# A change to a kernel

A Trainium2 kernel in raw Bass. Each change is traced through the code before it is run; then its result is given, and at the end why.

## The inputs

From the reference program:

~~~python
kernel_name = 'mk_gnn_preln_d1_gnn_r64_739004'
_drawn_inputs = setup_inputs
def setup_inputs(seed: int=0):
    np.random.seed(seed)
    _w = jnp.asarray
    def _rec_inputs():
        import jax
        import jax.numpy as jnp
        _gk = jax.random.key(seed)
        x = -0.000202 + 1 * jax.random.normal(jax.random.fold_in(_gk, 1), (100000, 128), jnp.float32)
        _s = jax.random.randint(jax.random.fold_in(_gk, 2), (25000,), 0, 100000, jnp.int32)
        _d = jax.random.randint(jax.random.fold_in(_gk, 3), (25000,), 0, 100000, jnp.int32)
        _loop = jnp.arange(100000, dtype=jnp.int32)
        src = jnp.concatenate([_s, _d, _loop])
        dst = jnp.concatenate([_d, _s, _loop])
        _o = jnp.argsort(dst, stable=True)
        src = src[_o]
        dst = dst[_o]
        return (x, src, dst)
    x, src, dst = _rec_inputs()
    def _L0_gnn_setup():
        import jax, jax.numpy as jnp
        import numpy as np
        N_NODES = 50000
        N_EDGES = 12500
        D_IN, D_HID, D_OUT = (128, 256, 128)
        key = jax.random.key(seed)
        ks = jax.random.split(key, 12)
        s = lambda k, fi, fo: jax.random.normal(k, (fi, fo), jnp.float32) * (1.0 / np.sqrt(fi))
        return {'features': jax.random.normal(ks[0], (N_NODES, D_IN), jnp.float32), 'ws0': s(ks[1], D_IN, D_HID), 'wn0': s(ks[2], D_IN, D_HID), 'b0': jnp.zeros((D_HID,), jnp.float32), 'ws1': s(ks[3], D_HID, D_HID), 'wn1': s(ks[4], D_HID, D_HID), 'b1': jnp.zeros((D_HID,), jnp.float32), 'ws2': s(ks[5], D_HID, D_OUT), 'wn2': s(ks[6], D_HID, D_OUT), 'b2': jnp.zeros((D_OUT,), jnp.float32), 'src': jax.random.randint(ks[7], (N_EDGES,), 0, N_NODES, jnp.int32), 'dst': jax.random.randint(ks[8], (N_EDGES,), 0, N_NODES, jnp.int32)}
    _L0_gnn_all = _L0_gnn_setup()
    _L0_gnn_in = {k: v for k, v in _L0_gnn_all.items() if k in ('ws0', 'wn0', 'b0', 'ws1', 'wn1', 'b1', 'ws2', 'wn2', 'b2')}
    del _L0_gnn_all
    return {'x': x, 'src': src, 'dst': dst, 'L0_gnn_ws0': _L0_gnn_in['ws0'], 'L0_gnn_wn0': _L0_gnn_in['wn0'], 'L0_gnn_b0': _L0_gnn_in['b0'], 'L0_gnn_ws1': _L0_gnn_in['ws1'], 'L0_gnn_wn1': _L0_gnn_in['wn1'], 'L0_gnn_b1': _L0_gnn_in['b1'], 'L0_gnn_ws2': _L0_gnn_in['ws2'], 'L0_gnn_wn2': _L0_gnn_in['wn2'], 'L0_gnn_b2': _L0_gnn_in['b2']}
def setup_inputs(seed=0):
    import zlib
    import numpy as np
    out = dict(_drawn_inputs(seed))
    spreads = {'L0_gnn_b0': (0.0, 0.1), 'L0_gnn_b1': (0.0, 0.1), 'L0_gnn_b2': (0.0, 0.1)}
    factors = {}
    for name, (base, spread) in spreads.items():
        noise = np.random.default_rng([zlib.crc32(name.encode()), seed]).standard_normal(out[name].shape)
        drawn = base * np.exp(spread * noise) if base else spread * noise
        out[name] = jnp.asarray(drawn.astype(out[name].dtype))
    for name, factor in factors.items():
        out[name] = (out[name] * factor).astype(out[name].dtype)
    return out
~~~

## The kernel

This version passes the check below. Parts that the changes do not touch are left out, as marked.

~~~python
import concourse.bass as bass
from concourse import mybir
from contextlib import ExitStack
FP32 = mybir.dt.float32
FP32R = mybir.dt.float32r
I32 = mybir.dt.int32
ALU = mybir.AluOpType
ACT = mybir.ActivationFunctionType
AX = mybir.AxisListType
P = 128
N_NODES = 100000
N_EDGES = 150000
D = 128
H = 256
PAIR = 2 * P
SLOTS = 4
# ... lines 17 to 24 stand in the diff
N_ROWS = NODE_TILES * P
N_PAD = 3 * TRIPLES * P
GROUP = 4 * P
GROUPS = N_ROWS // GROUP
ROW = 60
ROWS = N_EDGES // ROW
WIN = 300
SHARED_FROM = SHARED * TRIPLES
SHARED_CHUNK = SHARED_FROM // TP
SHARED_CHUNKS = CHUNKS - SHARED_CHUNK
EP = 125
# ... lines 36 to 46 stand in the diff
        self.n = use * slots + slot if not looped or slot else use * slots
        self.half = slot % 2
    def back(self, lag):
        at = self.slot - lag
        rounds = at // self.slots
# ... lines 52 to 56 left out
def peeled(step, first, last, total, slots=SLOTS):
    for n in range(first, last):
        step(Step(n // slots, n % slots, total, False, slots))
def looped(eng, step, first_use, last_use, total, slots=SLOTS):
    with eng.Fori(first_use, last_use) as i:
        for slot in range(slots):
            step(Step(i, slot, total, True, slots))
def pipeline(eng, step, total, lag, rounds=2, slots=SLOTS):
    assert lag < rounds * slots and total % slots == 0
    peeled(step, 0, rounds * slots, total, slots)
    looped(eng, step, rounds, total // slots, total, slots)
    peeled(step, total, total + lag, total, slots)
def build(nc, x, src, dst, dst_starts, windows, ws0, wn0, b0, ws1, wn1, b1, ws2, wn2, b2, out):
    p_dram = nc.dram_tensor("p_rows", [N_ROWS, H], FP32).ap()
    q_dram = nc.dram_tensor("q_rows", [N_ROWS, H], FP32).ap()
    z_dram = nc.dram_tensor("z_rows", [N_ROWS, D], FP32).ap()
    h0_sums = nc.dram_tensor("h0_sums", [N_ROWS, D], FP32).ap()
    p_sums = nc.dram_tensor("p_sums", [N_ROWS, H], FP32).ap()
    z_sums = nc.dram_tensor("z_sums", [N_ROWS, D], FP32).ap()
    y_dram = nc.dram_tensor("y_rows", [N_PAD, D], FP32).ap()
# ... lines 77 to 79 left out
    with ExitStack() as ctx:
        def sb(name, shape, dt=FP32):
            return ctx.enter_context(nc.sbuf_tensor(name, shape, dt))
        def sem(name):
            return ctx.enter_context(nc.semaphore(name))
# ... lines 85 to 90 left out
        ident = sb("ident", [P, P])
# ... lines 92 to 100 left out
        slot_index = sb("slot_index", [P, TILES], I32)
        slot_node = sb("slot_node", [P, TILES])
# ... lines 103 to 105 left out
        fast = sb("fast", [P, 1])
        general_flag = sb("general_flag", [1, 1], I32)
        layer_mem = sb("layer_mem", [P, LAYER_MEM])
        taken = [0]
        def part(a, b):
            at = taken[0]
# ... lines 112 to 117 left out
        WIDE = CHUNKS * WIN
# ... lines 119 to 129 left out
        win_mem = sb("win_mem", [P, CHUNKS * 2 * WIN], I32)
        win = win_mem[0:TP, :].rearrange("p (c e w) -> p c e w", c=CHUNKS, e=2)
        win_dst, win_src = win[:, :, 0, :], win[:, :, 1, :]
        wf_loop, wf_own, wf_next, wf_rank, wf_apart = (wide_part(i) for i in range(1, 6))
        wf_key_mem = sb("wf_key_mem", [P, GE_MEM])
        wf_key = wf_key_mem[0:TP, 0:WIDE].rearrange("p (c w) -> p c w", c=CHUNKS)
        loop_count = sb("loop_count", [TP, 1])
        nodes_in = sb("nodes_in", [TP, CHUNKS])
        nodes_total = sb("nodes_total", [TP, 1])
        keys = sb("keys", [TP, CHUNKS, P])
        keys_t = sb("keys_t", [P, TILES])
        empty_t = sb("empty_t", [P, TILES])
        key_i = sb("key_i", [P, TILES], I32)
        node_i = sb("node_i", [P, TILES], I32)
# ... lines 144 to 152 stand in the diff
        stored_rows = [sb(f"stored_rows{i}", [P, 2 * H]) for i in range(SLOTS)]
# ... lines 154 to 194 left out
        def ge_part(rows, width):
            at = ge_taken[0]
# ... lines 197 to 221 left out
        ps_agg, ps_turn = (ctx.enter_context(nc.psum_tensor(f"ps_{k}", [P, 512], FP32)) for k in ("agg", "turn"))
        ps_hid = [ctx.enter_context(nc.psum_tensor(f"ps_hid{i}", [P, 512], FP32)) for i in range(2)]
        ps_out = [ctx.enter_context(nc.psum_tensor(f"ps_out{i}", [P, 1024], FP32)) for i in range(2)]
        row_sums = [ps_agg[:, :], ps_turn[:, :], ps_hid[0][:, :], ps_hid[1][:, :]]
        l1_turn = [ps_out[0][:, i * 512:(i + 1) * 512] for i in range(2)]
# ... lines 227 to 232 stand in the diff
        dst_loaded, starts_loaded, counted = sem("dst_loaded"), sem("starts_loaded"), sem("counted")
# ... lines 234 to 241 stand in the diff
        padding_stored = sem("padding_stored")
# ... lines 243 to 272 left out
                    self.degree_done = sem("degree_done")
# ... lines 274 to 297 left out
        ge_nodes_set, ge_nodes_off = sem("ge_nodes_set"), sem("ge_nodes_off")
# ... lines 299 to 305 left out
        def all_stored(eng, stored, per_slot):
            for one in stored:
                eng.wait_ge(one, per_slot * 16)
        SLOT_USES = PAIRS // SLOTS
        TRIPLE_USES = TRIPLES // SLOTS
        CHUNK_ORDER = [c for one in zip(range(ACT_CHUNKS, CHUNKS), range(ACT_CHUNKS)) for c in one]
# ... lines 312 to 317 stand in the diff
            sp.dma_start(starts_b, dst_starts.rearrange("(a n) -> a n", a=1).to_broadcast([TP, ROWS])
# ... lines 319 to 328 left out
            sp.dma_start(weights[:, W2:W2 + 2, 0:D], wn2.rearrange("(k p) n -> p k n", p=P)).then_inc(w_loaded, 16)
            sp.dma_start(weights[:, W2:W2 + 2, D:2 * D], ws2.rearrange("(k p) n -> p k n", p=P)).then_inc(w_loaded, 16)
# ... lines 331 to 334 left out
            sp.dma_start(y_dram[N_ROWS:N_PAD, :].rearrange("(j p) f -> p j f", p=P),
                         ones[:, :].rearrange("p (a f) -> p a f", a=1).to_broadcast([P, 3 * TRIPLES - NODE_TILES, D])
                         ).then_inc(padding_stored, 16)
            def general(pass_no):
# ... lines 339 to 344 stand in the diff
                                     zero_rows[:, 0:NODE_TILES]).then_inc(ge_zeroed, 16)
# ... lines 346 to 348 left out
                    with sp.Fori(0, GROUPS) as i:
# ... lines 350 to 353 left out
                        sp.sem_inc(sp_may_load, 1)
                    sp.sem_inc(ge_cleared, 1)
                    if pass_no > 0:
                        rows, added = [None, (q_dram, p_sums), (y_dram, z_sums)][pass_no]
# ... lines 358 to 419 left out
        def _(pool):
# ... lines 421 to 426 left out
            for q in range(2):
                pool.memset(h_nbr[q][:, :, D:D + 2], 1.0).then_inc(nbr_cleared, 1)
            pool.memset(inv_degree[:, NODE_TILES:TILES], 1.0).then_inc(nbr_cleared, 1)
# ... lines 430 to 436 left out
            last_row = pool.snap(limit)
# ... lines 438 to 443 stand in the diff
                pool.wait_ge(ge_cleared, pass_no + 1)
                with_degree = pass_no == 0
                puts = 2 if with_degree else 1
                with pool.Fori(0, EW) as i:
                    pool.wait_ge(ge_index, i + (pass_no * EW + 1))
                    pool.sem_inc(pool_may_go, 1)
# ... lines 450 to 470 left out
                    pool.sem_inc(pool_may_go, 1)
                if pass_no == 0:
                    pool.wait_ge(ge_index_set, 1)
# ... lines 474 to 480 stand in the diff
                            pool.wait_ge(L0.gathered[first.slot], first.use * 32)
                        pool.tensor_copy(gather_at[first.slot][:, 0:2], slot_index[:, bass.ds(first.n * 2, 2)]
                                         ).then_inc(L0.index_copied, 1)
                    s = first.back(1)
                    if s.live():
                        if s.has(SLOTS):
                            pool.wait_ge(L0.normed, s.back(SLOTS).n + 1)
                        pool.wait_ge(L0.index_copied, s.n + 1)
                        pool.sem_inc(pool_may_go, 1)
                        for j in range(2):
                            pool.indirect_dma_start(raw[s.slot][0:rows, 2 + j, :], None, table,
                                                    bass.IndirectOffsetOnAxis(gather_at[s.slot][0:rows, j:j + 1], axis=0),
                                                    bounds_check=last_row, oob_is_err=False
                                                    ).then_inc(L0.gathered[s.slot], 16)
                    t, u = first.back(2), first.back(3)
                    if t.live():
                        pool.wait_ge(L0.moments_ready, t.n + 1)
                        pool.tensor_tensor(minus_mean[t.half][:, :], moments[t.half][:, :, 0], minus_ones[:, :], ALU.mult
                                           ).then_inc(L0.mean_turned, 1)
                        pool.wait_ge(L0.mean_turned, t.n + 1)
                        pool.wait_ge(L0.rstd_ready, t.n + 1)
                        if t.has(2):
                            pool.wait_ge(L0.normed, t.back(2).n + 1)
                        pool.tensor_tensor(shift[t.half][:, :], minus_mean[t.half][:, :], rstd[t.half][:, :], ALU.mult
                                           ).then_inc(L0.shift_ready, 1)
                    if u.live():
                        two = bass.ds(u.n * 2, 2)
# ... lines 508 to 514 stand in the diff
                        pool.wait_ge(freed, s.back(SLOTS).n + 1)
                    pool.wait_ge(layer.index_copied, s.n + 1)
                    pool.sem_inc(pool_may_go, 1)
# ... lines 518 to 523 left out
            def triple_gathers(s):
# ... lines 525 to 527 left out
                pool.sem_inc(pool_may_go, 1)
                for j in range(SHARED):
                    pool.indirect_dma_start(triple_rows_in[s.slot][:, j, :], None, z_dram,
                                            bass.IndirectOffsetOnAxis(gather_at[s.slot][:, j:j + 1], axis=0),
                                            bounds_check=last_row, oob_is_err=False
                                            ).then_inc(L2.gathered[s.slot], 16)
            pool.wait_ge(flag_set, 1)
# ... lines 535 to 543 stand in the diff
            all_stored(pool, L0.stored, 2 * SLOT_USES)
            general(1)
            gathers(L1, p_dram, nbr, L1.summed, H)
# ... lines 547 to 550 left out
        def _(act):
# ... lines 552 to 554 left out
            for c in range(ACT_CHUNKS):
                if c:
                    act.wait_ge(counted, c)
                act.activation(scratch_act, starts_b, ACT.Sign, scale=-1.0, bias=from_first[:, c:c + 1],
                               accum_out=below[:, c:c + 1]).then_inc(counted, 1)
            act.wait_ge(w_loaded, 16 * 7)
            act.activation(w_hi[:, :, :], weights[:, :, :], ACT.Copy).then_inc(w_hi_ready, 1)
            act.wait_ge(win_gathered, 16 * CHUNKS)
            act.wait_ge(counted, ACT_CHUNKS)
# ... lines 564 to 567 left out
            for c in range(CHUNKS):
                act.activation(wf_rank[:, c, :], win_dst[:, c, :], ACT.Identity, bias=tile_base[:, c:c + 1]
# ... lines 570 to 577 stand in the diff
                if not s.live():
                    return
                act.wait_ge(layer.gathered[s.slot], (s.use + 1) * 32)
# ... lines 581 to 584 left out
            def layer0(general):
                def step(first):
# ... lines 587 to 698 left out
        def _(dve):
# ... lines 700 to 713 left out
            def own_step(ins):
                done[0] += 1
                ins.then_inc(prep, 1)
                dve.wait_ge(prep, done[0])
# ... lines 718 to 746 left out
            dve.wait_ge(win_gathered, 16 * CHUNKS)
            dve.wait_ge(counted, ACT_CHUNKS)
# ... lines 749 to 752 left out
            dve.wait_ge(ranked, CHUNKS)
            own_step(dve.scalar_tensor_tensor(wf_own, wf_apart, P / 2, wf_own, op0=ALU.is_lt, op1=ALU.mult))
            own_step(dve.tensor_tensor(wf_loop, wf_own, wf_next, ALU.mult))
            dve.sem_inc(loops_found, 1)
# ... lines 757 to 824 stand in the diff
                    with_degree = pass_no == 0
# ... lines 826 to 875 left out
                    if pass_no > 0:
                        with dve.Fori(0, NODE_TILES) as i:
# ... lines 878 to 881 left out
                            if pass_no == 1:
                                made.then_inc(ge_q_made, 1)
                                dve.tensor_scalar(ge_alone[:, :], ge_base[:, bass.ds(i, 1)], 0.0, None,
                                                  op0=ALU.is_equal).then_inc(ge_q_made, 1)
# ... lines 886 to 890 left out
                    if pass_no == 1:
                        dve.memset(slot_node[:, :], -float(SENTINEL)).then_inc(ge_nodes_off, 1)
# ... lines 893 to 904 stand in the diff
                if s.has(SLOTS):
                    dve.wait_ge(L1.gathered[s.slot], s.use * 32)
                dve.tensor_copy(gather_at[s.slot][:, 0:2], slot_index[:, bass.ds(s.n * 2, 2)]
# ... lines 908 to 917 left out
            def means(layer, s, width, added):
# ... lines 919 to 921 left out
                for j in range(2):
                    last = dve.scalar_tensor_tensor(agg[s.half][:, j, 0:width],
                                                    row_sums[s.slot][:, j * H:j * H + width],
                                                    inv_degree[:, bass.ds(s.n * 2 + j, 1)],
                                                    added[:, j, 0:width], op0=ALU.mult, op1=ALU.add)
                last.then_inc(layer.agg_ready, 1)
            general(0)
            def layer0(first):
                t = first.back(1)
                if t.live():
                    dve.wait_ge(L0.own_loaded[t.slot], (t.use + 1) * 16)
                    dve.wait_ge(L0.gathered[t.slot], (t.use + 1) * 32)
# ... lines 934 to 964 left out
                if s.live():
                    dve.wait_ge(L0.summed, s.n + 1)
                    if s.has(2):
                        dve.wait_ge(L0.turned, s.back(2).n + 1)
                    two = bass.ds(s.n * 2, 2)
                    rows = ps_agg[:, :].rearrange("p (j f) -> p j f", j=2)
                    dve.scalar_tensor_tensor(degree[s.half][:, :], rows[:, :, D], fast[:, :], base_degree[:, two],
                                             op0=ALU.mult, op1=ALU.add).then_inc(L0.degree_done, 1)
                    dve.scalar_tensor_tensor(agg[s.half][:, :, 0:D], h_own[s.half][:, :, :], fast[:, :],
                                             rows[:, :, 0:D], op0=ALU.mult, op1=ALU.add).then_inc(L0.own_added, 1)
                    dve.wait_ge(L0.degree_done, s.n + 1)
                    dve.reciprocal(inv_degree[:, two], degree[s.half][:, :]).then_inc(L0.recip_done, 1)
                if t.live():
                    dve.wait_ge(L0.p_ready, t.n + 1)
                    dve.wait_ge(L0.scale_ready, t.n + 1)
                    for j in range(2):
                        last = dve.scalar_tensor_tensor(q_out[t.slot][:, j, :], p_out[t.slot][:, j, :],
# ... lines 982 to 993 left out
                if t.live():
# ... lines 995 to 997 left out
                    dve.tensor_tensor(hid_lo[t.half][:, :, :], h1[t.half][:, :, :],
# ... lines 999 to 1005 stand in the diff
                nbr_lo_part(L1, first.back(4), L1_SPLIT, H)
# ... lines 1007 to 1017 left out
                if t.live():
# ... lines 1019 to 1021 left out
                    for j in range(2):
                        last = dve.scalar_tensor_tensor(y_out[t.slot][:, j, :], z_out[t.slot][:, j, :],
# ... lines 1024 to 1032 left out
            def layer2(first):
# ... lines 1034 to 1039 left out
                if s.live():
# ... lines 1041 to 1047 left out
                    for j in range(3):
                        last = dve.scalar_tensor_tensor(y_plus_sums[s.half][:, j, :],
# ... lines 1050 to 1054 left out
                if t.live():
                    dve.wait_ge(L2.x_added, t.n + 1)
                    dve.wait_ge(L2.y_added, t.n + 1)
                    if t.has(SLOTS):
                        dve.wait_ge(L2.stored[t.slot], t.use * 16)
                    dve.tensor_tensor(triple_out[t.slot], x_plus_b2[t.half], y_plus_sums[t.half],
                                      ALU.add).then_inc(L2.rows_ready, 1)
            dve.tensor_copy(b2_held, b2_rows[:, :]).then_inc(L2.b2_put, 1)
            dve.wait_ge(L2.b2_put, 1)
            pipeline(dve, layer2, TRIPLES, 6, rounds=3)
# ... lines 1065 to 1085 stand in the diff
                    with_degree = pass_no == 0
                    fetches = 3 if with_degree else 2
                    first = pass_no * EW
                    with pe.Fori(0, EW) as i:
                        pe.wait_ge(ge_spread, i + (first + 1))
                        nc.tensor.matmul(ps_hid[1][0:EP, 0:EP], ge_dst_b[:, :], ident[0:EP, 0:EP],
                                         is_transpose=True, start=True, stop=True).then_inc(ge_turned, 1)
# ... lines 1093 to 1100 left out
            pe.wait_ge(flag_set, 1)
            pe.wait_ge(nbr_cleared, SLOTS + 3)
            general(0)
            def product(o, pairs):
                terms = [t for (a_hi, a_lo), (b_hi, b_lo) in pairs
                         for t in ((a_hi, b_hi), (a_hi, b_lo), (a_lo, b_hi))]
                for n, (a, b) in enumerate(terms):
                    ins = nc.tensor.matmul(o, a, b, start=n == 0, stop=n == len(terms) - 1)
                return ins
            def layer0(s):
                t = s.back(4)
                if t.live():
                    pe.wait_ge(L0.lo_ready, t.n + 1)
                    if t.has(2):
                        pe.wait_ge(L0.h1_made, t.back(2).n + 1)
                    for m in range(2):
                        out_features = slice(m * P, (m + 1) * P)
                        last = product(ps_hid[t.half][:, m * PAIR:(m + 1) * PAIR],
                                       [((w_hi[:, W0 + k, out_features], w_lo[:, W0 + k, out_features]),
                                         (cat_hi[t.half][:, k, :], cat_lo[t.half][:, k, :])) for k in range(2)])
                    last.then_inc(L0.hid_done, 1)
                t = s.back(2)
                if t.live():
                    pe.wait_ge(L0.selected, t.n + 1)
                    pe.wait_ge(L0.normed, t.n + 1)
                    if t.has(1):
                        pe.wait_ge(L0.degree_done, t.back(1).n + 1)
                        pe.wait_ge(L0.own_added, t.back(1).n + 1)
                    for j in range(2):
                        last = nc.tensor.matmul(ps_agg[:, j * H:j * H + D + 2], select[t.half][:, j, :].bitcast(FP32),
                                                h_nbr[t.half][:, j, :], start=True, stop=True)
                    last.then_inc(L0.summed, 1)
                t = s.back(3)
                if t.live():
                    pe.wait_ge(L0.agg_ready, t.n + 1)
                    if t.has(1):
                        pe.wait_ge(L0.lo_ready, t.back(1).n + 1)
                    for j in range(2):
                        for k, rows in enumerate((h_own[t.half], agg[t.half])):
                            at = k * PAIR + j * P
                            last = nc.tensor.matmul(ps_turn[:, at:at + P], rows[:, j, 0:D], ident[:, :],
                                                    is_transpose=True, start=True, stop=True)
                    last.then_inc(L0.turned, 1)
                t = s.back(5)
                if t.live():
                    pe.wait_ge(L0.h1_lo_ready, t.n + 1)
                    if t.has(2):
                        pe.wait_ge(L0.rows_ready, t.back(2).n + 1)
                    for j in range(2):
                        nodes = slice(j * P, (j + 1) * P)
                        last = product(ps_out[t.half][:, j * 2 * H:(j + 1) * 2 * H], [
                            ((hid_hi[t.half][:, m, nodes], hid_lo[t.half][:, m, nodes]),
# ... lines 1153 to 1159 stand in the diff
                    pe.wait_ge(L1.nbr_split, s.n + 1)
                    pe.wait_ge(L1.gathered[s.slot], (s.use + 1) * 32)
# ... lines 1162 to 1187 left out
                if t.live():
# ... lines 1189 to 1191 left out
                    for m in range(2):
                        for j in range(2):
                            at = m * PAIR + j * P
# ... lines 1195 to 1244 left out
~~~

## The check

Each version is built for the chip and then run in the instruction-level simulator with its race detector on. The run must end, and the outputs must be finite and agree with the reference within bounds. A version can fail by a data race, a semaphore race, a deadlock, NaN or inf, wrong values, a read of memory that it has not written, or a refusal by the build. The simulator fills memory that was never written with NaN and refuses most reads of bytes that still belong to an earlier tile.

## Change 1, to the kernel above

~~~diff
--- before.py
+++ after.py
@@ -17,8 +17,8 @@
 PAIRS = -(-N_NODES // (PAIR * SLOTS)) * SLOTS
 NODE_TILES = 2 * PAIRS
 SHARED = 2
-CHUNKS = 7
-ACT_CHUNKS = 4
+CHUNKS = 9
+ACT_CHUNKS = 5
 TRIPLES = -(-NODE_TILES // (3 * SLOTS)) * SLOTS
 TP = -(-3 * TRIPLES // CHUNKS)
 TILES = CHUNKS * TP
@@ -36,11 +36,13 @@
 EW = N_EDGES // EP
 SENTINEL = 1 << 20
 EPS = 1e-5
-ROUNDS = 13
+ROUNDS = 14
 SLOT_ROWS = P
+CHUNK_USES = TP // (2 * SLOTS)
+ROUND_USES = ROUNDS // 2
 L1_SPLIT = 1
-LAYER_MEM = 12600
-GE_MEM = 2400
+LAYER_MEM = 16200
+GE_MEM = 2700
 class Step:
     def __init__(self, use, slot, total, looped, slots):
         self.use, self.slot, self.total, self.looped, self.slots = use, slot, total, looped, slots
@@ -144,9 +146,12 @@
         shared_keys = sb("shared_keys", [TP, SHARED * SHARED_CHUNKS, P])
         triple_index = sb("triple_index", [P, TRIPLES * SHARED], I32)
         triple_node = sb("triple_node", [P, TRIPLES * 2 * SHARED])
-        spare = [layer_mem[:, 4096 + i * SHARED_FROM:4096 + (i + 1) * SHARED_FROM] for i in range(4)]
-        shared_t, shared_empty = spare[0], spare[1]
-        shared_i, merged_i = (t.bitcast(I32) for t in spare[2:4])
+        spare = [win_mem[:, 1712 + i * SHARED_FROM:1712 + (i + 1) * SHARED_FROM] for i in range(4)]
+        shared_t, shared_empty = (t.bitcast(FP32) for t in spare[0:2])
+        shared_i, merged_i = spare[2:4]
+        best_now = [sb(f"best_now{i}", [TP, 8]) for i in range(2)]
+        edge_count = sb("edge_count", [TP, CHUNKS])
+        over = sb("over", [TP, CHUNKS + 2 * SHARED_CHUNKS])
         faults = sb("faults", [P, 8])
         fault_sum = sb("fault_sum", [P, 1])
         loaded_rows = [sb(f"loaded_rows{i}", [P, 2 * H]) for i in range(SLOTS)]
@@ -227,6 +232,7 @@
         l1_out = [ps_out[1][:, i * 512:(i + 1) * 512] for i in range(2)]
         x_plus_b2 = [ps_out[0][:, i * 512:i * 512 + 3 * D].rearrange("p (j f) -> p j f", j=3) for i in range(2)]
         b2_held = ps_out[1][:, 0:D]
+        strips = [ps_agg[:, D + 2 + j * H:D + 2 + j * H + TP] for j in range(2)]
         w_loaded, bias_loaded = sem("w_loaded"), sem("bias_loaded")
         iota_made, const_made = sem("iota_made"), sem("const_made")
         w_hi_ready, w_ready = sem("w_hi_ready"), sem("w_ready")
@@ -234,8 +240,10 @@
         rows_found, win_gathered = sem("rows_found"), sem("win_gathered")
         ranked, loops_found, loops_counted = sem("ranked"), sem("loops_found"), sem("loops_counted")
         shared_made, shared_turned = sem("shared_made"), sem("shared_turned")
+        edges_found, edges_counted = sem("edges_found"), sem("edges_counted")
+        tables_made, keys_put, strips_read, shared_read = (
+            sem("tables_made"), sem("keys_put"), sem("strips_read"), sem("shared_read"))
         prep = sem("prep")
-        keys_copied = sem("keys_copied")
         keys_ready, keys_taken, keys_turned = sem("keys_ready"), sem("keys_taken"), sem("keys_turned")
         faults_ready, faults_summed, flag_set = sem("faults_ready"), sem("faults_summed"), sem("flag_set")
         rows_made, base_turned = sem("rows_made"), sem("base_turned")
@@ -312,6 +320,13 @@
         CHUNK_ORDER += [c for c in range(CHUNKS) if c not in CHUNK_ORDER]
         GENERAL = [(x, h0_sums, D), (p_dram, p_sums, H), (z_dram, z_sums, D)]
         ZERO_ROWS = 4 * P
+        def chunk_uses(c):
+            return c * CHUNK_USES, min((c + 1) * CHUNK_USES, SLOT_USES)
+        def run_uses(eng, step, first, last, peel):
+            split = min(max(first, peel), last)
+            peeled(step, first * SLOTS, split * SLOTS, PAIRS)
+            if split < last:
+                looped(eng, step, split, last, PAIRS)
         block = ctx.enter_context(nc.Block())
         @block.sync
         def _(sp):
@@ -339,6 +354,7 @@
                 table, sums, width = GENERAL[pass_no]
                 with sp.If(sp.value_load(general_flag[0:1, 0:1], min_val=0, max_val=1) != 0):
                     if pass_no == 0:
+                        sp.wait_ge(tables_made, 1)
                         sp.dma_start(src_all[:, :], src_flat).then_inc(ge_loaded, 16)
                         sp.wait_ge(ge_zero_made, 1)
                         sp.dma_start(degree_dram.rearrange("(a p c) o -> a p (c o)", a=1, p=P)[0],
@@ -438,6 +454,7 @@
             def general_sums(pass_no):
                 table, sums, width = GENERAL[pass_no]
                 if pass_no == 0:
+                    pool.wait_ge(tables_made, 1)
                     pool.memset(zero_rows[:, :], 0.0).then_inc(ge_zero_made, 1)
                     pool.iota(slot_index[:, :], pattern=[[P, TILES]], base=0, channel_multiplier=1
                               ).then_inc(ge_index_set, 1)
@@ -474,7 +491,7 @@
             def general(pass_no):
                 with pool.If(pool.value_load(general_flag[0:1, 0:1], min_val=0, max_val=1) != 0):
                     general_sums(pass_no)
-            def layer0_gathers(table, rows):
+            def layer0_gathers(table, rows, by_chunk):
                 def step(first):
                     if first.live():
                         if first.has(SLOTS):
@@ -508,7 +525,13 @@
                         pool.wait_ge(L0.recip_done, u.n + 1)
                         pool.tensor_tensor(self_scale[:, two], inv_degree[:, two], fast[:, :].to_broadcast([P, 2]),
                                            ALU.mult).then_inc(L0.scale_ready, 1)
-                pipeline(pool, step, PAIRS, 3)
+                if not by_chunk:
+                    pipeline(pool, step, PAIRS, 3)
+                    return
+                for c in range(CHUNKS):
+                    pool.wait_ge(tables_made, c + 1)
+                    run_uses(pool, step, *chunk_uses(c), 2)
+                peeled(step, PAIRS, PAIRS + 3, PAIRS)
             def gathers(layer, table, rows_in, freed, width):
                 def gather(s):
                     if s.has(SLOTS):
@@ -535,9 +558,9 @@
             pool.wait_ge(nbr_cleared, SLOTS + 3)
             with pool.If(pool.value_load(general_flag[0:1, 0:1], min_val=0, max_val=1) != 0):
                 general_sums(0)
-                layer0_gathers(h0_sums, P)
+                layer0_gathers(h0_sums, P, False)
             with pool.Else():
-                layer0_gathers(x, SLOT_ROWS)
+                layer0_gathers(x, SLOT_ROWS, True)
             for q in range(SLOTS):
                 pool.memset(nbr[q][:, :, :], 0.0).then_inc(nbr_cleared, 1)
             pool.wait_ge(nbr_cleared, SLOTS + 3 + SLOTS)
@@ -570,8 +593,10 @@
                                ).then_inc(ranked, 1)
             act.wait_ge(loops_found, 1)
             act.activation(wf_next, wf_loop, ACT.Copy, accum_out=loop_count[:, :]).then_inc(loops_counted, 1)
-            act.wait_ge(keys_turned, 1)
-            act.activation(keys_t[:, 4 * TP:TILES], l1_turn[1][:, 0:(CHUNKS - 4) * TP], ACT.Copy).then_inc(keys_copied, 1)
+            act.wait_ge(edges_found, 1)
+            for c in range(CHUNKS):
+                act.activation(wf_apart[:, c, :], wf_own[:, c, :], ACT.Copy, accum_out=edge_count[:, c:c + 1]
+                               ).then_inc(edges_counted, 1)
             def flagged():
                 return act.value_load(general_flag[0:1, 0:1], min_val=0, max_val=1) != 0
             def nbr_hi_part(layer, s, tiles, width):
@@ -757,68 +782,93 @@
             dve.wait_ge(ranked, 2 * CHUNKS)
             dve.scalar_tensor_tensor(wf_key[:, :, :], win_src, float(P), wf_rank, op0=ALU.mult, op1=ALU.add)
             own_step(dve.scalar_tensor_tensor(wf_own, wf_apart, P / 2, wf_loop, op0=ALU.is_lt, op1=ALU.subtract))
+            dve.sem_inc(edges_found, 1)
             own_step(dve.tensor_tensor(wf_key[:, :, :], wf_key[:, :, :], wf_own, ALU.mult))
             dve.memset(keys[:, :, ROUNDS * 8:P], 0.0)
-            for r in range(ROUNDS):
-                best = [keys[:, c, r * 8:(r + 1) * 8] for c in range(CHUNKS)]
-                for c in range(CHUNKS):
-                    if r:
-                        dve.wait_ge(keys_taken, (r - 1) * CHUNKS + c + 1)
-                    dve.max(best[c], wf_key[:, c, :]).then_inc(keys_ready, 1)
-                if r < ROUNDS - 1:
-                    for c in range(CHUNKS):
-                        dve.wait_ge(keys_ready, r * CHUNKS + c + 1)
-                        dve.match_replace(wf_key[:, c, :], best[c], wf_key[:, c, :], 0.0).then_inc(keys_taken, 1)
-            dve.wait_ge(keys_ready, ROUNDS * CHUNKS)
-            for j in range(SHARED):
-                for q in range(SHARED_CHUNKS):
-                    ranks = len(range(j, P, SHARED))
-                    last = dve.tensor_copy(shared_keys[:, j * SHARED_CHUNKS + q, P - ranks:P][:, ::-1],
-                                           keys[:, SHARED_CHUNK + q, j::SHARED])
-            last.then_inc(shared_made, 1)
             dve.tensor_scalar(below[:, :], wf_rank[:, :, WIN - 1], P + 1.0, None, op0=ALU.is_lt)
             dve.wait_ge(loops_counted, 1)
-            dve.tensor_tensor(faults[0:TP, 2:3], nodes_total[:, :], loop_count[:, :], ALU.not_equal)
-            own_step(dve.reduce_max(faults[0:TP, 4:5], keys[:, :, ROUNDS * 8 - 1], AX.X))
+            own_step(dve.tensor_tensor(faults[0:TP, 2:3], nodes_total[:, :], loop_count[:, :], ALU.not_equal))
             dve.reduce_sum(faults[0:TP, 3:4], below[:, :], AX.X)
-            dve.wait_ge(keys_turned, 1)
-            own_step(dve.tensor_copy(keys_t[:, 0:4 * TP], l1_turn[0][:, 0:4 * TP]))
-            dve.wait_ge(keys_copied, 1)
-            own_step(dve.tensor_scalar(key_i[:, :], keys_t[:, :], -1.0, None, op0=ALU.add))
-            dve.tensor_scalar(slot_index[:, :], key_i[:, :], 7, None, op0=ALU.logical_shift_right)
+            for r in range(ROUNDS):
+                best = keys[:, 0, r * 8:(r + 1) * 8]
+                if r:
+                    dve.wait_ge(keys_taken, r)
+                dve.max(best, wf_key[:, 0, :]).then_inc(keys_ready, 1)
+                dve.wait_ge(keys_ready, r + 1)
+                dve.match_replace(wf_key[:, 0, :], best, wf_key[:, 0, :], 0.0).then_inc(keys_taken, 1)
+                if r == 7:
+                    dve.wait_ge(edges_counted, CHUNKS)
+                    dve.tensor_scalar(over[:, 0:CHUNKS], edge_count[:, :], 8.0 * ROUNDS - 0.5, None, op0=ALU.is_gt)
+                    for j in range(SHARED):
+                        at = CHUNKS + j * SHARED_CHUNKS
+                        last = dve.scalar_tensor_tensor(
+                            over[:, at:at + SHARED_CHUNKS], edge_count[:, j * SHARED_CHUNKS:(j + 1) * SHARED_CHUNKS], 2.0,
+                            edge_count[:, SHARED_CHUNK:CHUNKS], op0=ALU.mult, op1=ALU.add)
+                    own_step(last)
+                    own_step(dve.tensor_scalar(over[:, CHUNKS:], over[:, CHUNKS:], 2.0 * P + 0.5, None, op0=ALU.is_gt))
+                    dve.reduce_max(faults[0:TP, 4:5], over[:, :], AX.X).then_inc(faults_ready, 1)
+                if r == 10:
+                    dve.wait_ge(faults_summed, 1)
+                    own_step(dve.reduce_sum(fault_sum[:, :], ps_out[1][:, 0:8], AX.X))
+                    dve.tensor_scalar(fast[:, :], fault_sum[:, :], 0.0, None, op0=ALU.is_equal)
+                    own_step(dve.tensor_scalar(general_flag[:, :], fault_sum[0:1, :], 0.0, None, op0=ALU.is_gt))
+                    dve.sem_inc(flag_set, 1)
+            def chunk_tables(c):
+                tiles = slice(c * TP, (c + 1) * TP)
+                dve.wait_ge(keys_turned, c + 1)
+                own_step(dve.tensor_copy(keys_t[:, tiles], strips[0]))
+                dve.tensor_scalar(empty_t[:, tiles], keys_t[:, tiles], 0.0, -float(SENTINEL), op0=ALU.is_equal,
+                                  op1=ALU.mult)
+                own_step(dve.tensor_scalar(key_i[:, tiles], keys_t[:, tiles], -1.0, None, op0=ALU.add))
+                dve.tensor_scalar(slot_index[:, tiles], key_i[:, tiles], 7, None, op0=ALU.logical_shift_right)
+                own_step(dve.tensor_scalar(node_i[:, tiles], key_i[:, tiles], P - 1, None, op0=ALU.bitwise_and))
+                dve.tensor_tensor(slot_node[:, tiles], node_i[:, tiles], empty_t[:, tiles], ALU.add
+                                  ).then_inc(tables_made, 1)
+                dve.wait_ge(tables_made, c + 1)
+            chunk_tables(0)
+            def round_of(c, h):
+                def begin(use):
+                    dve.max(best_now[h][:, :], wf_key[:, c, :]).then_inc(keys_ready, 1)
+                    n = use * 2 + (h - (c - 1) * 2 * CHUNK_USES)
+                    dve.wait_ge(keys_ready, n + (ROUNDS * c + 1))
+                    dve.tensor_copy(keys[:, c, bass.ds(n * 8, 8)], best_now[h][:, :]).then_inc(keys_put, 1)
+                    dve.match_replace(wf_key[:, c, :], best_now[h][:, :], wf_key[:, c, :], 0.0).then_inc(keys_taken, 1)
+                def end(use):
+                    n = use * 2 + (h - (c - 1) * 2 * CHUNK_USES)
+                    dve.wait_ge(keys_taken, n + (ROUNDS * c + 1))
+                    dve.wait_ge(keys_put, n + (ROUNDS * (c - 1) + 1))
+                return begin, end
+            def shared_columns(c):
+                for j in range(SHARED):
+                    ranks = len(range(j, P, SHARED))
+                    last = dve.tensor_copy(shared_keys[:, j * SHARED_CHUNKS + c - SHARED_CHUNK, P - ranks:P][:, ::-1],
+                                           keys[:, c, j::SHARED])
+                last.then_inc(shared_made, 1)
+            def shared_column_turned(c, j):
+                at = j * TRIPLES + (c - SHARED_CHUNK) * TP
+                return dve.tensor_copy(shared_t[:, at:at + TP], strips[1 - j])
             n_own = SHARED_FROM
-            dve.wait_ge(shared_turned, 1)
-            skipped = SHARED_FROM - SHARED_CHUNK * TP
-            for j in range(SHARED):
-                last = dve.tensor_copy(shared_t[:, j * TRIPLES:(j + 1) * TRIPLES],
-                                       ps_hid[j][:, skipped:skipped + TRIPLES])
-            own_step(last)
-            own_step(dve.scalar_tensor_tensor(shared_empty[:, :], keys_t[:, 0:n_own], 0.0, shared_t[:, :],
-                                              op0=ALU.is_gt, op1=ALU.mult))
-            dve.reduce_max(faults[:, 5:6], shared_empty[:, :], AX.X).then_inc(faults_ready, 1)
-            own_step(dve.tensor_scalar(empty_t[:, :], keys_t[:, :], 0.0, -float(SENTINEL), op0=ALU.is_equal,
-                                       op1=ALU.mult))
-            dve.wait_ge(faults_summed, 1)
-            own_step(dve.reduce_sum(fault_sum[:, :], ps_out[1][:, 0:8], AX.X))
-            dve.tensor_scalar(fast[:, :], fault_sum[:, :], 0.0, None, op0=ALU.is_equal)
-            own_step(dve.tensor_scalar(general_flag[:, :], fault_sum[0:1, :], 0.0, None, op0=ALU.is_gt))
-            dve.sem_inc(flag_set, 1)
-            own_step(dve.tensor_scalar(node_i[:, :], key_i[:, :], P - 1, None, op0=ALU.bitwise_and))
-            own_step(dve.tensor_tensor(slot_node[:, :], node_i[:, :], empty_t[:, :], ALU.add))
-            own_step(dve.tensor_tensor(keys_t[:, 0:n_own], keys_t[:, 0:n_own], shared_t[:, :], ALU.add))
-            dve.tensor_scalar(merged_i[:, :], keys_t[:, 0:n_own], -1.0, None, op0=ALU.add)
-            dve.tensor_scalar(shared_i[:, :], shared_t[:, :], -1.0, None, op0=ALU.add)
-            own_step(dve.tensor_scalar(shared_empty[:, :], shared_t[:, :], 0.0, -float(SENTINEL), op0=ALU.is_equal,
-                                       op1=ALU.mult))
-            dve.tensor_scalar(triple_index[:, :].rearrange("p (s j) -> p j s", j=SHARED),
-                              merged_i[:, :].rearrange("p (j s) -> p j s", j=SHARED), 7, None,
-                              op0=ALU.logical_shift_right)
-            own_step(dve.tensor_scalar(shared_i[:, :], shared_i[:, :], P - 1, None, op0=ALU.bitwise_and))
             blocks = triple_node[:, :].rearrange("p (s b) -> p b s", b=2 * SHARED)
-            dve.tensor_copy(blocks[:, 0:SHARED, :], slot_node[:, 0:n_own].rearrange("p (j s) -> p j s", j=SHARED))
-            own_step(dve.tensor_tensor(blocks[:, SHARED:2 * SHARED, :],
-                                       shared_i[:, :].rearrange("p (j s) -> p j s", j=SHARED),
-                                       shared_empty[:, :].rearrange("p (j s) -> p j s", j=SHARED), ALU.add))
+            def merge_keys():
+                dve.wait_ge(shared_read, SHARED_CHUNKS)
+                own_step(dve.tensor_tensor(keys_t[:, 0:n_own], keys_t[:, 0:n_own], shared_t[:, :], ALU.add))
+            def integer_keys():
+                dve.tensor_scalar(merged_i[:, :], keys_t[:, 0:n_own], -1.0, None, op0=ALU.add)
+                own_step(dve.tensor_scalar(shared_i[:, :], shared_t[:, :], -1.0, None, op0=ALU.add))
+            def triple_indices():
+                dve.tensor_scalar(shared_empty[:, :], shared_t[:, :], 0.0, -float(SENTINEL), op0=ALU.is_equal,
+                                  op1=ALU.mult)
+                own_step(dve.tensor_scalar(triple_index[:, :].rearrange("p (s j) -> p j s", j=SHARED),
+                                           merged_i[:, :].rearrange("p (j s) -> p j s", j=SHARED), 7, None,
+                                           op0=ALU.logical_shift_right))
+            def own_blocks():
+                own_step(dve.tensor_scalar(shared_i[:, :], shared_i[:, :], P - 1, None, op0=ALU.bitwise_and))
+                own_step(dve.tensor_copy(blocks[:, 0:SHARED, :],
+                                         slot_node[:, 0:n_own].rearrange("p (j s) -> p j s", j=SHARED)))
+            def shared_blocks():
+                own_step(dve.tensor_tensor(blocks[:, SHARED:2 * SHARED, :],
+                                           shared_i[:, :].rearrange("p (j s) -> p j s", j=SHARED),
+                                           shared_empty[:, :].rearrange("p (j s) -> p j s", j=SHARED), ALU.add))
             def general(pass_no):
                 table, sums, width = GENERAL[pass_no]
                 with dve.If(dve.value_load(general_flag[0:1, 0:1], min_val=0, max_val=1) != 0):
@@ -893,12 +943,13 @@
                         dve.wait_ge(ge_nodes_off, 1)
                     if with_degree:
                         dve.memset(triple_node[:, :], -float(SENTINEL)).then_inc(ge_nodes_set, 1)
+                        dve.memset(triple_index[:, :], 0).then_inc(ge_nodes_set, 1)
                         dve.wait_ge(ge_base_loaded, 16)
                         dve.wait_ge(ge_index_set, 1)
                         dve.tensor_scalar(base_degree[:, 0:NODE_TILES], ge_base[:, :], 1.0, None, op0=ALU.max)
                         dve.tensor_scalar(slot_node[:, 0:NODE_TILES], ge_base[:, :], 0.0, iota_col[:, :], op0=ALU.mult,
                                           op1=ALU.add).then_inc(ge_nodes_set, 1)
-                        dve.wait_ge(ge_nodes_set, 2)
+                        dve.wait_ge(ge_nodes_set, 3)
             def copies_index(s):
                 if not s.live():
                     return
@@ -999,7 +1050,43 @@
                                       hid_hi[t.half][:, :, :].bitcast(FP32), ALU.subtract).then_inc(L0.h1_lo_ready, 1)
             dve.wait_ge(nbr_cleared, SLOTS + 3)
             dve.wait_ge(bias_loaded, 32)
-            pipeline(dve, layer0, PAIRS, 6, rounds=3)
+            def layer0_by_chunk():
+                for k in range(CHUNKS):
+                    first, last = chunk_uses(k)
+                    c = k + 1
+                    if c == CHUNKS:
+                        pieces = [merge_keys, integer_keys, triple_indices, own_blocks, shared_blocks]
+                        for n in range(first * SLOTS, first * SLOTS + 2 * len(pieces)):
+                            if (n - first * SLOTS) % 2 == 0:
+                                pieces[(n - first * SLOTS) // 2]()
+                            peeled(layer0, n, n + 1, PAIRS)
+                        rest = first + -(-2 * len(pieces) // SLOTS)
+                        peeled(layer0, first * SLOTS + 2 * len(pieces), rest * SLOTS, PAIRS)
+                        run_uses(dve, layer0, rest, last, 3)
+                        continue
+                    halves = [round_of(c, h) for h in range(2)]
+                    def step(s):
+                        begin, end = halves[s.slot // 2]
+                        (end if s.slot % 2 else begin)(s.use)
+                        layer0(s)
+                    run_uses(dve, step, first, first + ROUND_USES, 3)
+                    at = (first + ROUND_USES) * SLOTS
+                    if c >= SHARED_CHUNK:
+                        shared_columns(c)
+                    peeled(layer0, at, at + 2, PAIRS)
+                    chunk_tables(c)
+                    if c >= SHARED_CHUNK:
+                        shared_column_turned(c, 0).then_inc(strips_read, 1)
+                    peeled(layer0, at + 2, at + SLOTS, PAIRS)
+                    if c >= SHARED_CHUNK:
+                        dve.wait_ge(shared_turned, c - SHARED_CHUNK + 1)
+                        shared_column_turned(c, 1).then_inc(shared_read, 1)
+                    run_uses(dve, layer0, first + ROUND_USES + 1, last, 3)
+                peeled(layer0, PAIRS, PAIRS + 6, PAIRS)
+            with dve.If(dve.value_load(general_flag[0:1, 0:1], min_val=0, max_val=1) != 0):
+                pipeline(dve, layer0, PAIRS, 6, rounds=3)
+            with dve.Else():
+                layer0_by_chunk()
             general(1)
             def layer1(first):
                 copies_index(first)
@@ -1065,21 +1152,29 @@
         @block.tensor
         def _(pe):
             pe.wait_ge(const_made, 2)
-            pe.wait_ge(keys_ready, ROUNDS * CHUNKS)
-            for c in range(CHUNKS):
-                at = (c % 4) * TP
-                last = nc.tensor.matmul(l1_turn[c // 4][:, at:at + TP], keys[:, c, :], ident[0:TP, 0:TP],
-                                        is_transpose=True, start=True, stop=True)
-            last.then_inc(keys_turned, 1)
-            pe.wait_ge(shared_made, 1)
-            for j in range(SHARED):
-                for q in range(SHARED_CHUNKS):
-                    last = nc.tensor.matmul(ps_hid[j][:, q * TP:(q + 1) * TP], shared_keys[:, j * SHARED_CHUNKS + q, :],
-                                            ident[0:TP, 0:TP], is_transpose=True, start=True, stop=True)
-            last.then_inc(shared_turned, 1)
             pe.wait_ge(faults_ready, 1)
             nc.tensor.matmul(ps_out[1][:, 0:8], ones[:, :], faults[:, :], start=True, stop=True
                              ).then_inc(faults_summed, 1)
+            def turn_chunk(c):
+                if c:
+                    pe.wait_ge(keys_put, ROUNDS * c)
+                    pe.wait_ge(tables_made, c)
+                else:
+                    pe.wait_ge(keys_ready, ROUNDS)
+                if c > SHARED_CHUNK:
+                    pe.wait_ge(shared_read, c - SHARED_CHUNK)
+                last = nc.tensor.matmul(strips[0], keys[:, c, :], ident[0:TP, 0:TP], is_transpose=True,
+                                        start=True, stop=True)
+                if c >= SHARED_CHUNK:
+                    pe.wait_ge(shared_made, c - SHARED_CHUNK + 1)
+                    last = nc.tensor.matmul(strips[1], shared_keys[:, c - SHARED_CHUNK, :], ident[0:TP, 0:TP],
+                                            is_transpose=True, start=True, stop=True)
+                last.then_inc(keys_turned, 1)
+            def turn_shared(c):
+                pe.wait_ge(strips_read, c - SHARED_CHUNK + 1)
+                nc.tensor.matmul(strips[0], shared_keys[:, SHARED_CHUNKS + c - SHARED_CHUNK, :], ident[0:TP, 0:TP],
+                                 is_transpose=True, start=True, stop=True).then_inc(shared_turned, 1)
+            turn_chunk(0)
             def general(pass_no):
                 table, sums, width = GENERAL[pass_no]
                 with pe.If(pe.value_load(general_flag[0:1, 0:1], min_val=0, max_val=1) != 0):
@@ -1153,7 +1248,27 @@
                              tuple(w[:, W1 + 2 * m:W1 + 2 * m + 2, :].rearrange("p t n -> p (t n)") for w in (w_hi, w_lo)))
                             for m in range(2)])
                     last.then_inc(L0.dense_done, 1)
-            pipeline(pe, layer0, PAIRS, 5)
+            def layer0_by_chunk():
+                for k in range(CHUNKS):
+                    first, last = chunk_uses(k)
+                    c = k + 1
+                    if c == CHUNKS:
+                        run_uses(pe, layer0, first, last, 2)
+                        continue
+                    run_uses(pe, layer0, first, first + ROUND_USES, 2)
+                    at = (first + ROUND_USES) * SLOTS
+                    peeled(layer0, at, at + 1, PAIRS)
+                    turn_chunk(c)
+                    peeled(layer0, at + 1, at + 3, PAIRS)
+                    if c >= SHARED_CHUNK:
+                        turn_shared(c)
+                    peeled(layer0, at + 3, at + SLOTS, PAIRS)
+                    run_uses(pe, layer0, first + ROUND_USES + 1, last, 2)
+                peeled(layer0, PAIRS, PAIRS + 5, PAIRS)
+            with pe.If(pe.value_load(general_flag[0:1, 0:1], min_val=0, max_val=1) != 0):
+                pipeline(pe, layer0, PAIRS, 5)
+            with pe.Else():
+                layer0_by_chunk()
             general(1)
             def layer1(s):
                 if s.live():
~~~

### Trace

Step 1. The hunks in order.
- Constants: CHUNKS 7 to 9, ACT_CHUNKS 4 to 5, ROUNDS 13 to 14, larger LAYER_MEM and GE_MEM, new CHUNK_USES and ROUND_USES.
- `spare` moves from layer_mem to win_mem columns 1712 on; new `best_now`, `edge_count`, `over`.
- `strips` are two column ranges of `ps_agg`; eight new semaphores, and `keys_copied` goes.
- `chunk_uses` and `run_uses` split the layer-0 loop by chunk.
- sync and pool: `tables_made` waits on the general path, and per-chunk waits on the fast path.
- act: `edge_count` by accumulation; the old `keys_t` copy goes.
- dve: chunk 0 is ranked up front, chunks 1 to 8 inside layer 0; faults come from counts; merging is cut into pieces; an If/Else surrounds layer 0.
- dve general: `triple_index` is cleared, and the wait goes from 2 to 3.
- tensor: the turns become `turn_chunk` and `turn_shared`, placed inside layer 0 except `turn_chunk(0)`, which comes ahead of it.

Step 2. Numbers. PAIRS = 392, SLOT_USES = 98, NODE_TILES = 784, TRIPLES = 264, TP = 792/9 = 88, TILES = 792. SHARED_FROM = 528, so SHARED_CHUNK = 6 and SHARED_CHUNKS = 3, with 528 = 6*88 exactly. CHUNK_USES = 11: 44 pairs, or 88 tiles, per chunk. The last chunk runs uses 88 to 98. ROUND_USES = 7, two rounds per use, 14 rounds. 14*8 = 112 keys, and the memset covers 112 to 128. WIDE = 2700 fits GE_MEM, and six parts make 16200. `spare` ends at 1712 + 2112 = 3824 of 5400. The counts agree. Other users of win_mem are in omitted lines; the SBUF total cannot be formed.

Step 3. Do the new fault tests protect the table? `edge_count > 111.5` permits 112 keys. For sharing, 2*own + shared > 256.5 is a fault; that own plus the rounded-up half fits 128 is the same condition as no fault, and at j = 1, which takes the rounded-down half, it suffices too. The pairing uses chunks 0-2 and 3-5 against 6-8, matching `j * TRIPLES + (c - 6) * 88`. Closed.

Step 4. Prep ordering. act writes `wf_apart` after `edges_found`, which dve raises after `own_step` has completed the last read of `wf_apart`. dve reads `edge_count` after `edges_counted` 9. `faults_ready` follows column 4, and PE then sums. `flag_set` comes at r == 10, after act has finished with the wide parts. This holds.

Step 5. Round counters. For c = 1 and use 0, h = 0 gives n = 0: it waits for `keys_ready` 15, after 14 from chunk 0, and then `keys_taken` 15 and `keys_put` 1. At use 6, h = 1, n = 13: 28, 28, 14. For c = 8, first = 77, n again runs 0 to 13 and `keys_put` ends at 112 = ROUNDS*8, which is what `turn_chunk(8)` waits for. `best_now[h]` is rewritten only after `end` has waited for both of its readers. No semaphore mismatch here.

Step 6. Does pool meet a cycle? It waits `tables_made` c+1 before pair 44c. dve raises it after step at+1, with at = (first + 7)*4, for c = 1 that is 28. Pool may run to pair 43 on chunk 0's table alone. There is slack, so no hang.

Step 7. The riskiest place: `strips` occupy columns 130:218 and 386:474 of `ps_agg`, a [128, 512] fp32 tensor, one 2 KiB bank. Layer 0 writes columns 0:130 and 256:386 of that bank by matmul and dve reads them. The Trainium skill's PSUM page says that TensorE writing and VectorE reading one bank and quadrant at once is a collision, even at disjoint columns. Each pair of such accesses therefore needs an order. Overwriting by `start=True` is harmless, since no group there accumulates across instructions.

Step 8. How far behind is dve's read of `ps_agg`? The line that sets `s` in dve's layer0 is left out, so call its lag L. Pool step n ends with `pool.wait_ge(L0.recip_done, u.n + 1)`, u = n-3. dve step m begins by waiting for `L0.gathered` of pair m-1, issued in pool step m. Were L = 4, recip of n-3 would come in dve step n+1, which first needs the gather of pool step n+1, behind pool step n: a cycle in the passing code. So L is at most 3. The lag 5 on PE's dense product and 6 on dve's drain suit L = 3, dve one step behind PE.

Step 9. Trace chunk 1, at = 28, L = 3. PE step 28 writes the sums of pair 26 and raises `summed`, then turns pair 25 after `agg_ready` 26, then does the dense product of pair 23 after its `h1_lo_ready`. Then `turn_chunk(1)` waits for `keys_put` 14 and `tables_made` 1 and writes `strips[0]`. dve raised `keys_put` 14 before its step 28. dve reads pair 26's sums in step 29, after `summed` 27: the `degree` and `agg` instructions. Does any PE wait before the transpose require `own_added` of pair 26? The one on `ps_agg` in step 28 asks only for pair 25 (`t.back(1)`). `h1_lo_ready` of pair 23 cannot come in dve step 29: the printed q_out block precedes it there and, at the greatest lag of 6, would wait for pair 23's own dense result. Nothing orders the transpose against the read.

Step 10. The reverse side. dve runs `peeled(layer0, at, at + 2, PAIRS)` and then `tensor_copy(keys_t[:, tiles], strips[0])`. PE, after `turn_chunk`, goes to step 29: its matmul into `ps_agg` for pair 27 waits for `degree_done` and `own_added` of pair 26, already met in dve step 29, and for `selected` and `normed` of pair 27. No printed wait there is for the copy; `tables_made` is awaited only by the next `turn_chunk`. Whether `lo_ready` of pair 25 delays it depends on omitted lines; one step behind PE, it would be raised in dve step 29, before the copy. With L = 2 this pair still stands even if step 9's is ordered through `h1_lo_ready`.

Step 11. `turn_shared` repeats the shape for c = 6 to 8: after PE step at+2 it rewrites `strips[0]` behind `strips_read`, while dve may be in step at+3 reading pair at's sums. `strips_read` orders the strip against its own reader and the dve reads ahead of that one, not against the read of pair at's sums.

Step 12. Remaining places. The general path clears `triple_index`, and `ge_nodes_set` 3 counts its three increments. `merge_keys` waits for `shared_read` 3 and reads `shared_t` fully written. Every chunk of `slot_node` is written before its pairs are selected, in dve's own order.

Step 13. Weighing. Arithmetic, counters and deadlock freedom hold. The fault met is in PSUM: PE's transposes into `ps_agg` and dve's reads of the same bank have no ordering semaphore, first at chunk 1. The forecast is a data race by bank conflict; the doubt is the hidden lag lines and whether disjoint columns are reported.

Verdict before the run: it fails with a data race (chance of passing: 27 in 100).

### Result

The version failed with a data race.

~~~text
PsumBankConflict: PSUM bank conflict (core 0): DVE READ(ps_agg) and the earlier PE WRITE(ps_agg) both use PSUM bank 0, partitions 0-31, and nothing orders them: the earlier instruction is PE instruction #749 and engine DVE is only synchronized with PE instructions through #732.
Prior Instruction I-14527 :  PE Matmult wait:S[tables_made]>=1 out=[dt.float32@ps_agg_set+130:[[512, 128], [1, 88]]] in=[dt.float32@ident_set:[[128, 88], [1, 88]], dt.float32@keys_set+128:[[1152, 88], [1, 128]]] start_tensor_calc=True stop_tensor_calc=True is_transpose=True tile_size=(128, 128) tile_position=(0, 0)  update:S[keys_turned]++1
Current Instruction I-5872 : DVE TensorScalarPtr wait:S[turned_0]>=25 out=[dt.float32@degree0_set:[[2, 128], [1, 2]]] in=[dt.float32@ps_agg_set+128:[[512, 128], [256, 2]], dt.float32@fast_set:[[1, 128], [1, 1]], dt.float32@base_degree_set+52:[[792, 128], [1, 2]]] op0=AluOpType.mult reverse0=False op1=AluOpType.add reverse1=False apply_transpose=False is_tensor_scalar_addr=False is_scalar_tensor_tensor=True is_tensor_tensor_scan=False negate_second_output=False  update:S[degree_done]++1
~~~

## Trying a fix

Step 9: PE #749 is `turn_chunk(1)` writing `ps_agg` from column 130. DVE's degree read of pair 26 (`base_degree` column 52) is ordered only through PE #732. Steps 10 and 11 name the unguarded copy and `turn_shared`; whole strip exchanges must sit between successive sums.

~~~diff
--- before.py
+++ after.py
@@ -848,4 +848,11 @@
                 at = j * TRIPLES + (c - SHARED_CHUNK) * TP
                 return dve.tensor_copy(shared_t[:, at:at + TP], strips[1 - j])
+            turns = {}
+            def turn_tables(c):
+                chunk_tables(c)
+                if c >= SHARED_CHUNK:
+                    shared_column_turned(c, 0).then_inc(strips_read, 1)
+                    dve.wait_ge(shared_turned, c - SHARED_CHUNK + 1)
+                    shared_column_turned(c, 1).then_inc(shared_read, 1)
             n_own = SHARED_FROM
             blocks = triple_node[:, :].rearrange("p (s b) -> p b s", b=2 * SHARED)
@@ -1026,4 +1033,6 @@
                     dve.wait_ge(L0.degree_done, s.n + 1)
                     dve.reciprocal(inv_degree[:, two], degree[s.half][:, :]).then_inc(L0.recip_done, 1)
+                    if isinstance(s.n, int) and s.n in turns:
+                        turn_tables(turns.pop(s.n))
                 if t.live():
                     dve.wait_ge(L0.p_ready, t.n + 1)
@@ -1074,12 +1083,6 @@
                     if c >= SHARED_CHUNK:
                         shared_columns(c)
-                    peeled(layer0, at, at + 2, PAIRS)
-                    chunk_tables(c)
-                    if c >= SHARED_CHUNK:
-                        shared_column_turned(c, 0).then_inc(strips_read, 1)
-                    peeled(layer0, at + 2, at + SLOTS, PAIRS)
-                    if c >= SHARED_CHUNK:
-                        dve.wait_ge(shared_turned, c - SHARED_CHUNK + 1)
-                        shared_column_turned(c, 1).then_inc(shared_read, 1)
+                    turns[at - 2] = c
+                    peeled(layer0, at, at + SLOTS, PAIRS)
                     run_uses(dve, layer0, first + ROUND_USES + 1, last, 3)
                 peeled(layer0, PAIRS, PAIRS + 6, PAIRS)
@@ -1160,4 +1163,7 @@
                     pe.wait_ge(keys_put, ROUNDS * c)
                     pe.wait_ge(tables_made, c)
+                    sums_read = (chunk_uses(c - 1)[0] + ROUND_USES) * SLOTS - 1
+                    pe.wait_ge(L0.degree_done, sums_read)
+                    pe.wait_ge(L0.own_added, sums_read)
                 else:
                     pe.wait_ge(keys_ready, ROUNDS)
@@ -1260,8 +1266,9 @@
                     peeled(layer0, at, at + 1, PAIRS)
                     turn_chunk(c)
-                    peeled(layer0, at + 1, at + 3, PAIRS)
                     if c >= SHARED_CHUNK:
                         turn_shared(c)
-                    peeled(layer0, at + 3, at + SLOTS, PAIRS)
+                        pe.wait_ge(shared_read, c - SHARED_CHUNK + 1)
+                    pe.wait_ge(tables_made, c + 1)
+                    peeled(layer0, at + 1, at + SLOTS, PAIRS)
                     run_uses(pe, layer0, first + ROUND_USES + 1, last, 2)
                 peeled(layer0, PAIRS, PAIRS + 5, PAIRS)
~~~

PE now waits for both sum reads of pair at-2 (26 at chunk 1) before a strip. DVE takes the strips straight after those reads, before anything needing PE's next sum, and PE resumes only after `tables_made` and `shared_read`. That orders both directions. The new risk is a deadlock if DVE's omitted lag puts pair at-2 outside its peeled steps; lags 2 and 3 both fit. A later hidden fault remains possible. Chance of passing: 70 in 100.

The patched version passed the check.

The run confirms both directions of order in the simulator; the patched version was not run on a chip. The patch cures the conflict but adds more order than needed: PE waits for the whole table arithmetic through `tables_made`, where the strip copies would suffice. "Whole strip exchanges must sit between successive sums" is too strong as well: a sum may be written between a strip's write and its copy, if the copy waits for that sum. Pair `at - 2` falls in the peeled steps for the lags allowed for.

## Why change 1 failed

The Trainium skill's PSUM page decides the case: TensorE writing and VectorE reading one bank and quadrant together raise `PSUM_COLLISION`, even at disjoint columns. Before the change, the turns went to the banks of `ps_out` and `ps_hid`, and were finished before layer 0 began, so no strip shared `ps_agg` with the sums. A chip would likely be harmed whenever the two overlap in time (not run).

The trace in hindsight. The forecast was right. Step 9 decided it, naming the pair 26 collision that the message reports.

Step 1 is false: "eight new semaphores"; the diff adds six. Step 3's "permits 112 keys" is false: a count of 112 exceeds 111.5 and is a fault, so the test permits 111.

Step 8's "suit L = 3" guessed at a left-out line, and the patched run does not settle it: the patched version takes the strips after pair at-2's sum reads, which fits L = 2 as well as L = 3. Step 9's "in step 29" for the read of pair 26, step 10's "already met in dve step 29" and step 11's "step at+3" rest on that guess; at L = 2 each comes one step earlier. Step 10's "this pair still stands" is then false for pair 27, whose sums precede the copy through `summed`; pair 28's sums would be the unordered ones on printed lines, subject to omitted `lo_ready` code. The patched version orders the strip copy against PE's next sums, and `turn_shared` against DVE's reads of the sums.

To carry over. When a new PE write is put into a PSUM bank that another engine reads inside a pipeline, check that each PE write and each read of the same bank and quadrant by that engine are ordered one way or the other, even where the columns are disjoint. Either the write waits for the read, or the read waits for the write; this holds for the new write against the old reads, and for the old writes against the new data's reader.
